# Moving the fill of the key operand's ones rows from the Vector engine to the GpSimd start-up sequence

A Trainium2 kernel in raw Bass, reviewed for correctness before it was run.

## The reference

~~~python
import numpy as np
import jax
import jax.numpy as jnp
def _softmax(x, axis=-1):
    return jax.nn.softmax(x, axis=axis)
def _gelu(x):
    return jax.nn.gelu(x, approximate=True)
def _silu(x):
    return jax.nn.silu(x)
def _sigmoid(x):
    return jax.nn.sigmoid(x)
def _layernorm(x, axis=-1, eps=1e-05):
    m = jnp.mean(x, axis=axis, keepdims=True)
    v = jnp.var(x, axis=axis, keepdims=True)
    return (x - m) / jnp.sqrt(v + eps)
def _scatter_add(tgt, idx, src, axis=0):
    return tgt.at[idx].add(src)
def _segment_sum(src, seg, n):
    return jax.ops.segment_sum(src, seg, n)
kernel_name = 'mk_prb_d1_jaxref_r4_0041d0'
def setup_inputs(seed: int=0):
    np.random.seed(seed)
    _w = jnp.asarray
    def _L0_attn_setup():
        import jax, jax.numpy as jnp
        import numpy as np
        D_MODEL = 256
        NUM_HEADS = 16
        HEAD_DIM = D_MODEL // NUM_HEADS
        key = jax.random.key(seed)
        ks = jax.random.split(key, 5)
        B, S = (1, 1024)
        scale = 0.02
        return {'x': jax.random.normal(ks[0], (B, S, D_MODEL), dtype=jnp.float32), 'w_q': jax.random.normal(ks[1], (D_MODEL, D_MODEL), dtype=jnp.float32) * scale, 'w_k': jax.random.normal(ks[2], (D_MODEL, D_MODEL), dtype=jnp.float32) * scale, 'w_v': jax.random.normal(ks[3], (D_MODEL, D_MODEL), dtype=jnp.float32) * scale, 'w_o': jax.random.normal(ks[4], (D_MODEL, D_MODEL), dtype=jnp.float32) * scale}
    _L0_attn_in = _L0_attn_setup()
    def _L0_ffn_setup():
        import jax, jax.numpy as jnp
        import numpy as np
        BLOCK = 32
        BETA = 4.0
        RANGE_SCALE = 0.5
        FP4_MAX = 6.0
        TINY = 1e-30
        def _fp4_round(a):
            e = jnp.clip(jnp.floor(jnp.log2(jnp.maximum(a, TINY))), 0.0, 2.0)
            step = jnp.exp2(e - 1.0)
            return jnp.round(a / step) * step
        def mxfp4_pseudo_quant(x, delta, block_size=BLOCK, beta=BETA, range_scale=RANGE_SCALE):
            shp = x.shape
            xb = x.reshape(-1, block_size)
            amax = jnp.max(jnp.abs(xb), axis=-1, keepdims=True)
            e = jnp.floor(jnp.log2(jnp.maximum(amax, TINY)))
            scale = jnp.where(amax > 0, jnp.exp2(e - 2.0), 1.0)
            d = range_scale * jnp.tanh(beta * delta)
            scale = scale * jnp.exp2(d)
            xs = xb / scale
            q = jnp.sign(xs) * _fp4_round(jnp.clip(jnp.abs(xs), 0.0, FP4_MAX))
            y = scale * (xs + jax.lax.stop_gradient(q - xs))
            return y.reshape(shp)
        key = jax.random.key(seed)
        ks = jax.random.split(key, 5)
        B, S, D_IN, D_OUT = (4, 2048, 256, 256)
        x = jax.random.normal(ks[0], (B, S, D_IN), dtype=jnp.float32)
        weight = jax.random.normal(ks[1], (D_OUT, D_IN), dtype=jnp.float32) * 0.02
        bias = jax.random.normal(ks[2], (D_OUT,), dtype=jnp.float32) * 0.02
        delta_w = jax.random.normal(ks[3], (D_OUT, D_IN // BLOCK), dtype=jnp.float32) * 0.01
        delta_act = jax.random.normal(ks[4], (1,), dtype=jnp.float32) * 0.01
        return {'x': x, 'weight': weight, 'bias': bias, 'delta_w': delta_w, 'delta_act': delta_act}
    _L0_ffn_in = _L0_ffn_setup()
    _d = {'L0_attn_x': _L0_attn_in['x'], 'L0_attn_w_q': _L0_attn_in['w_q'], 'L0_attn_w_k': _L0_attn_in['w_k'], 'L0_attn_w_v': _L0_attn_in['w_v'], 'L0_attn_w_o': _L0_attn_in['w_o'], 'L0_ffn_weight': _L0_ffn_in['weight'], 'L0_ffn_bias': _L0_ffn_in['bias'], 'L0_ffn_delta_w': _L0_ffn_in['delta_w'], 'L0_ffn_delta_act': _L0_ffn_in['delta_act']}
    _x0 = _d['L0_attn_x']
    _d['L0_attn_x'] = jax.random.normal(jax.random.fold_in(jax.random.key(seed), 1), (4, 2048, 256), dtype=_x0.dtype)
    del _x0
    return _d
def reference(L0_attn_x, L0_attn_w_q, L0_attn_w_k, L0_attn_w_v, L0_attn_w_o, L0_ffn_weight, L0_ffn_bias, L0_ffn_delta_w, L0_ffn_delta_act):
    def _L0_attn_ref(x, w_q, w_k, w_v, w_o):
        import jax, jax.numpy as jnp
        import numpy as np
        D_MODEL = 256
        NUM_HEADS = 16
        HEAD_DIM = D_MODEL // NUM_HEADS
        B, S, _ = x.shape
        q = x @ w_q.T
        k = x @ w_k.T
        v = x @ w_v.T
        q = q.reshape(B, S, NUM_HEADS, HEAD_DIM)
        k = k.reshape(B, S, NUM_HEADS, HEAD_DIM)
        v = v.reshape(B, S, NUM_HEADS, HEAD_DIM)
        scale = HEAD_DIM ** (-0.5)
        scores = jnp.einsum('bqhd,bkhd->bhqk', q, k) * scale
        weights = jax.nn.softmax(scores, axis=-1)
        out = jnp.einsum('bhqk,bkhd->bqhd', weights, v)
        concat = out.reshape(B, S, D_MODEL)
        return concat @ w_o.T
    def _L0_ffn_ref(x, weight, bias, delta_w, delta_act):
        import jax, jax.numpy as jnp
        import numpy as np
        BLOCK = 32
        BETA = 4.0
        RANGE_SCALE = 0.5
        FP4_MAX = 6.0
        TINY = 1e-30
        def _fp4_round(a):
            e = jnp.clip(jnp.floor(jnp.log2(jnp.maximum(a, TINY))), 0.0, 2.0)
            step = jnp.exp2(e - 1.0)
            return jnp.round(a / step) * step
        def mxfp4_pseudo_quant(x, delta, block_size=BLOCK, beta=BETA, range_scale=RANGE_SCALE):
            shp = x.shape
            xb = x.reshape(-1, block_size)
            amax = jnp.max(jnp.abs(xb), axis=-1, keepdims=True)
            e = jnp.floor(jnp.log2(jnp.maximum(amax, TINY)))
            scale = jnp.where(amax > 0, jnp.exp2(e - 2.0), 1.0)
            d = range_scale * jnp.tanh(beta * delta)
            scale = scale * jnp.exp2(d)
            xs = xb / scale
            q = jnp.sign(xs) * _fp4_round(jnp.clip(jnp.abs(xs), 0.0, FP4_MAX))
            y = scale * (xs + jax.lax.stop_gradient(q - xs))
            return y.reshape(shp)
        x_q = mxfp4_pseudo_quant(x, delta_act)
        w_q = mxfp4_pseudo_quant(weight, delta_w.reshape(-1, 1))
        return jnp.einsum('bsd,od->bso', x_q, w_q) + bias
    x = L0_attn_x
    xn = _layernorm(x, axis=-1)
    x = x + _L0_attn_ref(xn, L0_attn_w_q, L0_attn_w_k, L0_attn_w_v, L0_attn_w_o) + _L0_ffn_ref(xn, L0_ffn_weight, L0_ffn_bias, L0_ffn_delta_w, L0_ffn_delta_act)
    return x
_drawn_inputs = setup_inputs
def setup_inputs(seed=0):
    import zlib
    import numpy as np
    out = dict(_drawn_inputs(seed))
    spreads = {}
    factors = {'L0_attn_w_q': 8.0,
     'L0_attn_w_k': 8.0,
     'L0_attn_w_v': 8.0,
     'L0_attn_w_o': 8.0,
     'L0_ffn_bias': 12.967,
     'L0_ffn_delta_w': 31.44}
    for name, (base, spread) in spreads.items():
        noise = np.random.default_rng([zlib.crc32(name.encode()), seed]).standard_normal(out[name].shape)
        drawn = base * np.exp(spread * noise) if base else spread * noise
        out[name] = jnp.asarray(drawn.astype(out[name].dtype))
    for name, factor in factors.items():
        out[name] = (out[name] * factor).astype(out[name].dtype)
    return out
~~~

## The kernel before

This version passed the check below.

Parts that the change does not touch are left out, as marked.

~~~python
from contextlib import ExitStack
import numpy as np
import concourse.bass as bass
from concourse import mybir
F32 = mybir.dt.float32
BF16 = mybir.dt.bfloat16
I32 = mybir.dt.int32
ALU = mybir.AluOpType
ACT = mybir.ActivationFunctionType
AX = mybir.AxisListType
P = 128
B, S, D = 4, 2048, 256
H, HD = 16, 16
NG = B * H
KB = S // P
QC = 512
NJ = S // QC
KK = D // P
NCH = B * S // QC
TC = QC // P
CPB = S // QC
NBLK, BLK = 8, 32
EPS = 1e-5
TINY = 1e-30
FP4_MAX = 6.0
LN2 = float(np.log(2.0))
BETA, RANGE = 4.0, 0.5
SCALE = HD ** -0.5
EXP_MASK = 0x7F800000
ROUND = 1.5 * 2.0 ** 23
Q_PARTS = (0, 0, 1, 1, 0, 2)
K_PARTS = (0, 1, 0, 1, 2, 0)
NPR = len(Q_PARTS)
KR = NPR * HD
KS = KR + 3
SLOTS = 4
LEAD = 7
LOAD = 16 * (2 * NPR + 1)
VE = 2 * HD
def build(nc, x, wqkT, wvT, woT, weight, bias, delta_w, delta_act, out):
    xf_dram = x.rearrange("b s d -> (b s) d")
    out_flat = out.rearrange("b s d -> (b s) d")
    parts_dram = nc.dram_tensor("parts", [B, 2, 3, D, S], BF16).ap()
    values_dram = nc.dram_tensor("values", [B * H, P, KB * VE], F32).ap()
    shift_dram = nc.dram_tensor("shift", [3, S], BF16).ap()
    attn_dram = nc.dram_tensor("attn", [B * D, S], F32).ap()
    base_dram = nc.dram_tensor("base", [B * S, D], F32).ap()
    with ExitStack() as ctx:
        def sb(name, shape, dt=F32):
            return ctx.enter_context(nc.sbuf_tensor(name, shape, dt))
        def psum(name, shape):
            return ctx.enter_context(nc.psum_tensor(name, shape, F32))
        def sem(name):
            return ctx.enter_context(nc.semaphore(name))
# ... lines 55 to 85 left out
        qop = sb("qop", [P, SLOTS, S], BF16)
        kop = sb("kop", [P, SLOTS, S], BF16)
        vop = sb("vop", [P, SLOTS, KB, VE])
        probs = sb("probs", [P, 2, NJ, QC])
# ... lines 90 to 125 left out
        ps_xb = ps_x[:, 0:KK * P // 2].bitcast(BF16).rearrange("p (k t) -> p k t", k=KK)
        s_const = sem("consts_ready")
        s_wl = sem("projection_weights_loaded")
        s_w = sem("linear_weights_loaded")
        s_ones = sem("key_ones_ready")
        s_wd = sem("w_dve_step")
        s_wf = sem("w_factors_ready")
# ... lines 133 to 211 left out
        def _(sp):
# ... lines 213 to 221 left out
                             (act_scale[:, 0:1], delta_act.rearrange("(a n) -> a n", a=1).to_broadcast([P, 1])),
                             (wo[:], woT.rearrange("(k p) n -> p k n", p=P)),
                             (bias_b[:], bias.rearrange("(a n) -> a n", a=1).to_broadcast([P, D]))):
                sp.dma_start(dst, src).then_inc(s_w, 16)
            def load_head(b, h, s):
                for op, which, parts in ((qop, 0, Q_PARTS), (kop, 1, K_PARTS)):
                    for r, part in enumerate(parts):
                        sp.dma_start(op[r * HD:(r + 1) * HD, s, :],
                                     parts_dram[bass.ds(b, 1), which, part, bass.ds(h * HD, HD), :]
                                     .rearrange("b p t -> (b p) t")).then_inc(s_ld[s], 16)
                sp.dma_start(vop[:, s].rearrange("p k e -> p (k e)"),
                             values_dram[bass.ds(b * H + h, 1)].rearrange("g p e -> (g p) e")
                             ).then_inc(s_ld[s], 16)
            def batch(b, last):
                for c in range(CPB):
                    n = b * CPB + c
                    if not (last and c >= CPB - 2):
                        sp.wait_ge(s_xn, TC * (n + 1))
                        load_chunk(n + 2, c % 2)
                    for j in range(4):
                        sp.wait_ge(s_c3, 4 * n + j + 3)
                        half = (j % 2) * P
                        sp.dma_start(parts_dram[bass.ds(b, 1), j // 2, :, half:half + P, c * QC:(c + 1) * QC]
                                     .rearrange("b c p t -> p (b c) t"), split[:, j]).then_inc(s_pst[j], 16)
                    sp.wait_ge(s_ve, 2 * (n + 1))
                    sp.dma_start(values_dram[bass.ds(b * H, H), :, c * TC * VE:(c + 1) * TC * VE]
                                 .rearrange("h p e -> p h e"),
                                 vbuf[:, c % 2].rearrange("p h t e -> p h (t e)")).then_inc(s_vst[c % 2], 16)
                    if last:
                        load_head(0, c, c)
            batch(0, False)
            with sp.Fori(1, B - 1) as b:
                batch(b, False)
            for j in range(4):
                sp.wait_ge(s_pst[j], 16 * CPB)
            for p in range(2):
                sp.wait_ge(s_vst[p], 16 * CPB // 2)
            batch(B - 1, True)
            for j in range(4):
                sp.wait_ge(s_pst[j], 16 * NCH)
            for p in range(2):
                sp.wait_ge(s_vst[p], 16 * NCH // 2)
            def load_shift(g, s):
                sp.wait_ge(s_sh, g + 1)
                sp.dma_start(shift_dram.rearrange("c (t q) -> t c q", q=P), shift_parts[:]).then_inc(s_shd, 16)
                sp.wait_ge(s_shd, 16 * (g + 1))
                sp.dma_start(qop[KR:KS, s, :], shift_dram).then_inc(s_shl, 16)
            sp.dma_start(f_x[:, 0], xf_dram[0:P, :]).then_inc(s_fx[0], 16)
            load_shift(0, 0)
            def store_base(g):
                sp.wait_ge(s_fy, g + 1)
                sp.dma_start(base_dram[bass.ds(g * P, P), :], f_y[:]).then_inc(s_fys, 16)
            def store_attn(i, u, count):
                sp.wait_ge(s_on, 2 * count)
                row = (i // (H // SLOTS)) * D + (i % (H // SLOTS)) * (SLOTS * HD) + u * HD
                for j in range(NJ):
                    sp.dma_start(attn_dram[bass.ds(row, HD), j * QC:(j + 1) * QC],
                                 o_norm[32 * j:32 * j + HD, :]).then_inc(s_ost, 16)
            def head(i, u, finish, last):
                g = i * SLOTS + u
                if not (last and u == SLOTS - 1):
                    sp.wait_ge(s_fxn, g)
                    sp.wait_ge(s_fxb, g)
                    sp.dma_start(f_x[:, (u + 1) % 2], xf_dram[bass.ds((g + 1) * P, P), :]
                                 ).then_inc(s_fx[(u + 1) % 2], 16)
                before = i if u else i - 1
                up = (u - 1) % SLOTS
                first = isinstance(i, int) and i == 0 and u == 0
                if not first:
                    store_base(g - 1)
                    store_attn(before, up, g)
                if finish:
                    f = (i - H // SLOTS) * SLOTS + u
                    sp.wait_ge(s_ost, 4 * 16 * g)
                    sp.wait_ge(s_oy, f + 1)
                    sp.wait_ge(s_fys, 16 * (g + f))
                    batch_row = (i // (H // SLOTS) - 1) * D
                    col = (i % (H // SLOTS)) * (SLOTS * P) + u * P
                    sp.dma_start(a_tile[:], attn_dram[bass.ds(batch_row, D), bass.ds(col, P)]
                                 .rearrange("(k p) t -> p k t", p=P)).then_inc(s_al, 16)
                    sp.dma_start(y_tile[:], base_dram[bass.ds(f * P, P), :]).then_inc(s_al, 16)
                if not first and not (last and u > 0):
                    sp.wait_ge(s_pv, g)
                    nxt = before + 1
                    load_head(nxt // (H // SLOTS), (nxt % (H // SLOTS)) * SLOTS + up, up)
                if not (last and u == SLOTS - 1):
                    load_shift(g + 1, (u + 1) % SLOTS)
                if finish:
                    sp.wait_ge(s_oy, f + 2)
                    sp.dma_start(out_flat[bass.ds(f * P, P), :], o_tile[:]).then_inc(s_fys, 16)
            all_heads(head)(sp)
            store_base(NG - 1)
            store_attn(NG // SLOTS - 1, SLOTS - 1, NG)
            sp.wait_ge(s_ost, 4 * 16 * NG)
            sp.wait_ge(s_fys, 16 * (2 * NG - H))
            last_batch = B - 1
            sp.dma_start(a_tail[:], attn_dram[last_batch * D:B * D, :].rearrange("(k p) t -> p k t", p=P)
                         ).then_inc(s_tl, 16)
            sp.dma_start(y_tail[:], base_dram[last_batch * S:B * S, :].rearrange("(t p) d -> p t d", p=P)
                         ).then_inc(s_tl, 16)
            for c in range(KB // 4):
                sp.wait_ge(s_ty, 2 * (c + 1))
                sp.dma_start(out_flat[last_batch * S + c * 4 * P:last_batch * S + (c + 1) * 4 * P, :]
                             .rearrange("(t p) d -> p t d", p=P), o_tail[:, 4 * c:4 * c + 4]).then_inc(s_out, 16)
            sp.wait_ge(s_out, 16 * KB // 4)
        @block.gpsimd
        def _(pool):
            for k, m in enumerate((identf, identb)):
                pool.memset(m[:], 0.0).then_inc(s_const, 1)
                pool.wait_ge(s_const, 2 * k + 1)
                pool.affine_select(out=m[:], in_=m[:], compare_op=ALU.not_equal, fill=1.0, base=0,
                                   pattern=[[-1, P]], channel_multiplier=1).then_inc(s_const, 1)
            pool.memset(eps_col[:], EPS).then_inc(s_const, 1)
            pool.memset(o_quot[:], 0.0).then_inc(s_const, 1)
            pool.memset(vbuf[:], 1.0).then_inc(s_const, 1)
            pool.sem_inc(s_c3, 2)
            def batch(b, last):
                for c in range(CPB):
                    for j in range(4):
                        k = (b * CPB + c) * 4 + j
                        pool.wait_ge(s_c2, k + 1)
                        pool.tensor_tensor(split[:, j, 2], rest[:, j % 2], split[:, j, 1],
                                           ALU.subtract).then_inc(s_c3, 1)
            batch(0, False)
            with pool.Fori(1, B - 1) as b:
                batch(b, False)
            batch(B - 1, True)
            def divide(count):
                pool.wait_ge(s_oi, count)
                pool.wait_ge(s_on, 2 * (count - 1))
                pool.tensor_tensor(o_quot[:, :, 0:HD], o_turn[:, :, 0:HD],
                                   o_inv[:].unsqueeze(2).to_broadcast([P, QC // 32, HD]), ALU.mult
                                   ).then_inc(s_oq, 1)
            def head(i, u, finish, last):
                g = i * SLOTS + u
                blocks = "p (b e) -> p b e"
                steps = 3
                pool.wait_ge(s_fx[u % 2], 16 * (i * 2 + u // 2 + 1))
                pool.wait_ge(s_fy, g)
                pool.tensor_tensor(f_xb[:], f_x[:, u % 2], bias_b[:], ALU.add).then_inc(s_fxb, 1)
                if not (isinstance(g, int) and g == 0):
                    divide(g)
                pool.wait_ge(s_fiv, g + 1)
                pool.tensor_tensor(f_xs[:].rearrange(blocks, b=NBLK), f_xn[:].rearrange(blocks, b=NBLK),
                                   f_inv[:].unsqueeze(2).to_broadcast([P, NBLK, BLK]), ALU.mult).then_inc(s_fp, 1)
                pool.wait_ge(s_fm, g + 1)
                pool.tensor_tensor(f_u[:], f_xc[:], f_magc[:], ALU.add).then_inc(s_fp, 1)
                pool.wait_ge(s_fp, steps * g + 2)
                pool.tensor_tensor(f_q[:], f_u[:], f_magc[:], ALU.subtract).then_inc(s_fp, 1)
                pool.wait_ge(s_fp, steps * g + 3)
                pool.wait_ge(s_ft, g)
                pool.tensor_tensor(f_qs[:].rearrange(blocks, b=NBLK), f_q[:].rearrange(blocks, b=NBLK),
                                   f_p4[:].unsqueeze(2).to_broadcast([P, NBLK, BLK]), ALU.mult).then_inc(s_fq, 1)
            all_heads(head)(pool)
            divide(NG)
        @block.scalar
        def _(act):
            act.wait_ge(s_const, 7)
            def deviation(n):
                act.wait_ge(s_var, n + 1)
                act.activation(sd[:], mv[:, :, 1], ACT.Sqrt, bias=eps_col[:], scale=1.0).then_inc(s_sd, 1)
            def factors():
                act.wait_ge(s_w, 16 * 5)
                act.activation(act_scale[:, 1:2], act_scale[:, 0:1], ACT.Tanh, scale=BETA
                               ).then_inc(s_wr, 1)
                act.activation(w_fac[:], w_delta[:], ACT.Tanh, scale=BETA).then_inc(s_wr, 1)
                act.wait_ge(s_wr, 2)
                act.activation(act_scale[:, 2:3], act_scale[:, 1:2], ACT.Exp, scale=RANGE * LN2
                               ).then_inc(s_wf, 1)
                act.activation(w_scl[:], w_fac[:], ACT.Exp, scale=RANGE * LN2).then_inc(s_wf, 1)
            def copy_xT(n, par):
                act.wait_ge(s_tp, 2 * n + 1)
                act.activation(xT[:, par, 0], ps_m[:, 0, 0], ACT.Copy).then_inc(s_xT0, 1)
            deviation(0)
            copy_xT(0, 0)
            def batch(b, last):
                for c in range(CPB):
                    n = b * CPB + c
                    for j in range(4):
                        act.wait_ge(s_pj, 4 * n + j + 1)
                        act.wait_ge(s_pst[j], 16 * n)
                        act.activation(split[:, j, 0], ps_s[:, j % 2], ACT.Copy).then_inc(s_c1, 1)
                        if j == 0 and not (last and c == CPB - 1):
                            deviation(n + 1)
                    if not (last and c == CPB - 1):
                        act.wait_ge(s_tp, 2 * n + 3)
                        act.wait_ge(s_vp, 2 * n)
                        act.activation(xT[:, (c + 1) % 2, 0], ps_m[:, 0, 0], ACT.Copy).then_inc(s_xT0, 1)
                    act.wait_ge(s_vst[c % 2], 16 * (2 * b + c // 2))
                    for k in range(2):
                        act.wait_ge(s_vp, 2 * n + k + 1)
                        act.activation(vbuf[:, c % 2, :, 2 * k:2 * k + 2, 0:HD].rearrange("p h t d -> p t h d"),
                                       ps_m[:, 1, k].rearrange("p (t h d) -> p t h d", t=2, h=H),
                                       ACT.Copy).then_inc(s_ve, 1)
                    if isinstance(b, int) and b == 0 and c == 0:
                        factors()
            batch(0, False)
            with act.Fori(1, B - 1) as b:
                batch(b, False)
            batch(B - 1, True)
            act.sem_inc(s_pr, 2)
            def copy_values(count):
                act.wait_ge(s_pv, count)
                act.wait_ge(s_ot, 2 * (count - 1))
                act.activation(o_raw[:], ps_o[:], ACT.Copy).then_inc(s_or, 1)
            def head(i, u, finish, last):
                g = i * SLOTS + u
                n = 4 * KB * g
                for t in range(KB):
                    for j in range(NJ):
                        act.wait_ge(s_sc, n + NJ * t + j + 1)
                        act.activation(probs[:, t % 2, j], ps_s[:, j % 2], ACT.Exp,
                                       scale=SCALE).then_inc(s_pr, 1)
                        if t == 0 and j == 1:
                            act.wait_ge(s_fx[u % 2], 16 * (i * 2 + u // 2 + 1))
                            act.wait_ge(s_fxc, g)
                            act.activation(f_xn[:], f_x[:, u % 2], ACT.Identity,
                                           bias=stats[:, 1, bass.ds(g, 1)], scale=stats[:, 0, bass.ds(g, 1)]
                                           ).then_inc(s_fxn, 1)
                        if t == 0 and j == 3 and not (isinstance(g, int) and g == 0):
                            copy_values(g)
                    if t == 14:
                        act.wait_ge(s_ft, g + 1)
                        act.wait_ge(s_fmm, g)
                        act.activation(f_qT[:], ps_xb, ACT.Copy).then_inc(s_fqT, 1)
            all_heads(head)(act)
            copy_values(NG)
        @block.tensor
        def _(pe):
            pe.wait_ge(s_const, 2)
            def transpose_x(n, par):
                pe.wait_ge(s_xn, TC * (n + 1))
# ... lines 454 to 497 left out
            def row_scores(tau, s, tile, p, first=False):
                if not first:
                    pe.wait_ge(s_mx, 2 * tau + p - 1)
                for c in range(2):
                    mm = pe.matmul(ps_m[:, p, c], qop[0:KR, s, tile * P:(tile + 1) * P],
                                   kop[0:KR, s, (2 * p + c) * QC:(2 * p + c + 1) * QC], start=True, stop=True)
                mm.then_inc(s_ms, 1)
            def transpose_shift(g):
                pe.wait_ge(s_nm, g + 1)
                pe.transpose(ps_x[0:KB, 0:P], negmax[:], identf[:]).then_inc(s_nt, 1)
            pe.wait_ge(s_wp, 1)
            pe.wait_ge(s_ones, 1)
            for tau in range(KB + LEAD):
                if tau % KB == 0:
# ... lines 512 to 523 left out
            def head(i, u, finish, last):
# ... lines 525 to 529 left out
                def scores(t, j):
                    pe.wait_ge(s_pr, n + NJ * t + j + 1)
                    pe.matmul(ps_s[:, j % 2], kop[0:KS, u, t * P:(t + 1) * P], qop[0:KS, u, j * QC:(j + 1) * QC],
                              start=True, stop=True).then_inc(s_sc, 1)
                def maxima(t, p):
# ... lines 535 to 541 left out
                for t in range(KB):
# ... lines 543 to 547 left out
                    if t == 12 and finish:
                        pe.wait_ge(s_al, 32 * (g - H + 1))
                        if more:
                            pe.wait_ge(s_hd, 3 * (g + 1) + 2)
                        else:
                            pe.wait_ge(s_fy, g)
                        for k in range(KK):
                            mm = pe.matmul(ps_x[:, 0:D], a_tile[:, k], wo[:, k], start=(k == 0), stop=(k == KK - 1))
                        mm.then_inc(s_om, 1)
                    if t == 14:
                        pe.wait_ge(s_fq, g + 1)
                        if finish:
                            pe.wait_ge(s_oy, g - H + 2)
                        else:
                            pe.wait_ge(s_hd, 3 * (g + 1) + 2)
                        for k in range(KK):
# ... lines 564 to 576 left out
                    elif not (isinstance(g, int) and g == 0):
                        values(n - NJ * KB, KB - 1, (u - 1) % SLOTS)
                    scores(t, 2)
                    scores(t, 3)
                    maxima(t, 0)
                    maxima(t, 1)
            all_heads(head)(pe)
            values(NJ * KB * (NG - 1), KB - 1, SLOTS - 1)
            pe.wait_ge(s_tl, 32)
            pe.wait_ge(s_pr, NJ * KB * NG + 2)
            pe.wait_ge(s_mx, 2 * KB * NG)
            for c in range(KB // 2):
                if c >= 6:
                    pe.wait_ge(s_ty, c - 5)
                bank = (ps_m[:, 0, 0], ps_m[:, 0, 1], ps_m[:, 1, 0], ps_m[:, 1, 1], ps_s[:, 0], ps_s[:, 1])[c % 6]
                for t in range(2):
                    for k in range(KK):
                        tok = (2 * c + t) * P
                        mm = pe.matmul(bank[:, t * D:(t + 1) * D], a_tail[:, k, tok:tok + P], wo[:, k],
                                       start=(k == 0), stop=(k == KK - 1))
                mm.then_inc(s_tm, 1)
        @block.vector
        def _(dve):
            done = {}
            def step(s, ins, base=0):
                done[s.name] = done.get(s.name, 0) + 1
                ins.then_inc(s, 1)
                dve.wait_ge(s, base + done[s.name])
            dve.sem_inc(s_oy, 1)
            dve.sem_inc(s_r1, 2)
            blocks = "p o (b e) -> p (o b) e"
            flat = "p o b -> p (o b)"
            wide = [P, 2 * NBLK, BLK]
            def weight0():
                dve.wait_ge(s_w, 16 * 5)
                step(s_wd, dve.tensor_reduce(w_amax[:].rearrange(flat), w_raw[:].rearrange(blocks, b=NBLK), AX.X,
                                             ALU.max, apply_absolute_value=True))
                step(s_wd, dve.tensor_scalar(w_pow[:], w_amax[:], TINY, None, ALU.max))
                step(s_wd, dve.tensor_scalar(w_pow[:].bitcast(I32), w_pow[:].bitcast(I32), EXP_MASK, None,
                                             ALU.bitwise_and))
                dve.wait_ge(s_wf, 2)
                dve.tensor_scalar(act_scale[:, 3:4], act_scale[:, 2:3], 0.25, None, ALU.mult)
                step(s_wd, dve.scalar_tensor_tensor(w_scl[:], w_pow[:], 0.25, w_scl[:], ALU.mult, ALU.mult))
                step(s_wd, dve.reciprocal(w_inv[:], w_scl[:]))
            def weight1():
                step(s_wd, dve.tensor_tensor(w_xs[:].rearrange(blocks, b=NBLK), w_raw[:].rearrange(blocks, b=NBLK),
                                             w_inv[:].rearrange(flat).unsqueeze(2).to_broadcast(wide), ALU.mult))
                dve.tensor_scalar(w_xs[:], w_xs[:], FP4_MAX, -FP4_MAX, ALU.min, ALU.max).then_inc(s_wf, 1)
                dve.wait_ge(s_wf, 3)
                dve.tensor_scalar(w_mag[:].bitcast(I32), w_xs[:].bitcast(I32), EXP_MASK, None,
                                  ALU.bitwise_and).then_inc(s_wf, 1)
                dve.wait_ge(s_wf, 4)
                dve.tensor_scalar(w_mag[:], w_mag[:], 1.0, 0.5 * ROUND, ALU.max, ALU.mult).then_inc(s_wf, 1)
            def weight2():
                dve.wait_ge(s_wf, 5)
                step(s_wd, dve.tensor_tensor(w_xs[:], w_xs[:], w_mag[:], ALU.add))
                step(s_wd, dve.tensor_tensor(w_xs[:], w_xs[:], w_mag[:], ALU.subtract))
                step(s_wd, dve.scalar_tensor_tensor(w_xs[:].rearrange(blocks, b=NBLK), w_xs[:].rearrange(blocks, b=NBLK),
                                                    act_scale[:, 2:3],
                                                    w_scl[:].rearrange(flat).unsqueeze(2).to_broadcast(wide),
                                                    ALU.mult, ALU.mult))
            def weight3():
                dve.wait_ge(s_wt, 1)
                turned = ps_x[:].rearrange("p (k n) -> p k n", k=KK)
                step(s_wd, dve.tensor_copy(w_parts[:, 0], turned))
                step(s_wd, dve.tensor_tensor(w_rest[:], turned, w_parts[:, 0], ALU.subtract))
                step(s_wd, dve.tensor_copy(w_parts[:, 1], w_rest[:]))
                dve.tensor_tensor(w_parts[:, 2], w_rest[:], w_parts[:, 1], ALU.subtract).then_inc(s_wp, 1)
            def stats_of(n, par, loads):
                dve.wait_ge(s_xl[par], 16 * loads)
                for t in range(TC):
                    dve.bn_stats(bn[:, t], x_in[:, par, t]).then_inc(s_st, 1)
                dve.wait_ge(s_st, 10 * n + 4)
                dve.memset(held[:, 0:1], 0.0).then_inc(s_st, 1)
                for t in range(TC):
                    ins = dve.bn_aggr(mv[:, t], bn[:, t])
                    ins.then_inc(s_st, 1)
                dve.wait_ge(s_st, 10 * n + 9)
                dve.sem_inc(s_var, 1)
            def normalise(n, par):
                dve.wait_ge(s_sd, n + 1)
                dve.reciprocal(rstd4[:], sd[:]).then_inc(s_st, 1)
                dve.wait_ge(s_st, 10 * n + 10)
                dve.tensor_copy(stats[:, 0, bass.ds(n * TC, TC)], rstd4[:])
                dve.scalar_tensor_tensor(stats[:, 1, bass.ds(n * TC, TC)], mv[:, :, 0], -1.0, rstd4[:],
                                         ALU.mult, ALU.mult)
                for t in range(TC):
                    dve.tensor_scalar(xn[:, par, t], x_in[:, par, t], mv[:, t, 0:1], rstd4[:, t:t + 1],
                                      ALU.subtract, ALU.mult).then_inc(s_xn, 1)
                dve.wait_ge(s_xn, TC * (n + 1))
            stats_of(0, 0, 1)
            normalise(0, 0)
            dve.wait_ge(s_tp, 2)
            dve.tensor_copy(xT[:, 0, 1], ps_m[:, 0, 1]).then_inc(s_xT1, 1)
            def batch(b, last):
                for c in range(CPB):
                    n = b * CPB + c
                    more = not (last and c == CPB - 1)
                    if more:
                        stats_of(n + 1, (c + 1) % 2, 2 * b + (c + 1) // 2 + 1)
                    for j in range(4):
                        dve.wait_ge(s_c1, 4 * n + j + 1)
                        dve.wait_ge(s_c3, 4 * n + j + 1)
                        dve.tensor_tensor(rest[:, j % 2], ps_s[:, j % 2], split[:, j, 0], ALU.subtract
                                          ).then_inc(s_r1, 1)
                        dve.wait_ge(s_r1, 4 * n + j + 3)
                        dve.tensor_copy(split[:, j, 1], rest[:, j % 2]).then_inc(s_c2, 1)
                        if j == 1 and more:
                            dve.wait_ge(s_tp, 2 * n)
                            normalise(n + 1, (c + 1) % 2)
                    if more:
                        dve.wait_ge(s_tp, 2 * n + 4)
                        dve.wait_ge(s_vp, 2 * n)
                        dve.tensor_copy(xT[:, (c + 1) % 2, 1], ps_m[:, 0, 1]).then_inc(s_xT1, 1)
                    if isinstance(b, int) and b == 0:
                        if c == 0:
                            dve.memset(kop[KR:KS, :, :], 1.0).then_inc(s_ones, 1)
                        else:
                            (weight0, weight1, weight2)[c - 1]()
            batch(0, False)
            weight3()
            with dve.Fori(1, B - 1) as b:
                batch(b, False)
            batch(B - 1, True)
            def take_max(tau, par, tile, p):
                dve.wait_ge(s_ms, 2 * tau + p + 1)
                dve.tensor_reduce(maxes[:, par, tile, p:p + 1], ps_m[:, p], AX.XY, ALU.max).then_inc(s_mx, 1)
            def negate_max(g, par):
                dve.wait_ge(s_mx, 2 * KB * (g + 1))
                dve.wait_ge(s_nt, g)
                dve.tensor_reduce(negmax[:], maxes[:, par], AX.X, ALU.max, negate=True).then_inc(s_nm, 1)
            def split_shift(g):
                row = ps_x[0:KB, 0:P]
                dve.wait_ge(s_nt, g + 1)
                dve.wait_ge(s_shd, 16 * g)
                dve.tensor_copy(shift_parts[:, 0], row).then_inc(s_hd, 1)
                dve.wait_ge(s_hd, 3 * g + 1)
                dve.tensor_tensor(shift_rest[:], row, shift_parts[:, 0], ALU.subtract).then_inc(s_hd, 1)
            def split_rest(g):
                dve.wait_ge(s_hd, 3 * g + 2)
                dve.tensor_copy(shift_parts[:, 1], shift_rest[:]).then_inc(s_hd, 1)
                dve.wait_ge(s_hd, 3 * g + 3)
                dve.tensor_tensor(shift_parts[:, 2], shift_rest[:], shift_parts[:, 1], ALU.subtract
                                  ).then_inc(s_sh, 1)
            for tau in range(KB + LEAD):
                for p in range(2):
                    take_max(tau, (tau // KB) % 2, tau % KB, p)
                if tau == KB:
                    negate_max(0, 0)
                if tau == KB + 2:
                    split_shift(0)
                    split_rest(0)
            def turn(count, half):
                if half == 0:
                    dve.wait_ge(s_or, count)
                    dve.wait_ge(s_oq, count - 1)
                blocks = slice(half * QC // 64, (half + 1) * QC // 64)
                dve.transpose(o_turn[:, blocks].rearrange("p k r -> p (k r)"),
                              o_raw[:, half * QC // 2:(half + 1) * QC // 2]).then_inc(s_ot, 1)
            def invert(count):
                dve.wait_ge(s_ot, 2 * count)
                dve.reciprocal(o_inv[:], o_turn[:, :, HD]).then_inc(s_oi, 1)
            def turn_back(count, half):
                if half == 0:
                    dve.wait_ge(s_oq, count)
                    dve.wait_ge(s_ost, 4 * 16 * (count - 1))
                blocks = slice(half * QC // 64, (half + 1) * QC // 64)
                dve.transpose(o_norm[:, half * QC // 2:(half + 1) * QC // 2],
                              o_quot[:, blocks].rearrange("p k r -> p (k r)")).then_inc(s_on, 1)
            def head(i, u, finish, last):
                g = i * SLOTS + u
                ahead = {t: (a, tile) for t, a, tile in max_tiles(u, last)}
                st = 10 * NCH + 5 * g
                more = not (last and u == SLOTS - 1)
                before = not (isinstance(g, int) and g == 0)
                for t in range(KB):
                    for p in range(2):
                        if t in ahead:
                            a, tile = ahead[t]
                            take_max(KB * (g + a) + tile, (u + a) % 2, tile, p)
                    if t == 0:
                        dve.wait_ge(s_fxn, g + 1)
                        dve.wait_ge(s_fq, g)
                        dve.tensor_reduce(f_amax[:], f_xn[:].rearrange("p (b e) -> p b e", b=NBLK), AX.X, ALU.max,
                                          apply_absolute_value=True).then_inc(s_st, 1)
                    if t == 1:
                        if before:
                            turn(g, 0)
                        dve.wait_ge(s_st, st + 1)
                        dve.tensor_scalar(f_amax[:], f_amax[:], TINY, None, ALU.max).then_inc(s_st, 1)
                    if t == 2:
                        if before:
                            turn(g, 1)
                        dve.wait_ge(s_st, st + 2)
                        dve.tensor_scalar(f_pow[:].bitcast(I32), f_amax[:].bitcast(I32), EXP_MASK, None,
                                          ALU.bitwise_and).then_inc(s_st, 1)
                    if t == 3:
                        if before:
                            invert(g)
                        dve.wait_ge(s_st, st + 3)
                        dve.tensor_scalar(f_p4[:], f_pow[:], 0.25, None, ALU.mult).then_inc(s_st, 1)
                        dve.tensor_scalar(f_scl[:], f_pow[:], act_scale[:, 3:4], None, ALU.mult).then_inc(s_st, 1)
                    if t == 4:
                        dve.wait_ge(s_st, st + 5)
                        dve.reciprocal(f_inv[:], f_scl[:]).then_inc(s_fiv, 1)
                        if before:
                            turn_back(g, 0)
                    if t == 5 and before:
                        turn_back(g, 1)
                    if t == 6:
                        dve.wait_ge(s_fp, 3 * g + 1)
                        dve.tensor_scalar(f_xc[:], f_xs[:], FP4_MAX, -FP4_MAX, ALU.min, ALU.max).then_inc(s_fxc, 1)
                    if t == 7:
                        dve.wait_ge(s_fxc, g + 1)
                        dve.tensor_scalar(f_mag[:].bitcast(I32), f_xc[:].bitcast(I32), EXP_MASK, None,
                                          ALU.bitwise_and).then_inc(s_fmg, 1)
                    if t == KB - LEAD - 1 and more:
                        negate_max(g + 1, (u + 1) % 2)
                    if t == 9:
                        dve.wait_ge(s_fmg, g + 1)
                        dve.tensor_scalar(f_magc[:], f_mag[:], 1.0, 0.5 * ROUND, ALU.max, ALU.mult
                                          ).then_inc(s_fm, 1)
                    if t == KB - LEAD + 1 and more:
                        split_shift(g + 1)
                    if t == KB - LEAD + 2 and more:
                        split_rest(g + 1)
                    if t == 12 and finish:
                        f = g - H
                        dve.wait_ge(s_om, f + 1)
                        dve.wait_ge(s_fys, 16 * (g + f))
                        dve.tensor_tensor(o_tile[:], ps_x[:, 0:D], y_tile[:], ALU.add).then_inc(s_oy, 1)
                    if t == 15:
                        dve.wait_ge(s_fmm, g + 1)
                        dve.wait_ge(s_fxb, g + 1)
                        dve.wait_ge(s_fys, 16 * (2 * g - H + 1) if finish else 16 * g)
                        dve.tensor_tensor(f_y[:], ps_x[:, 0:D], f_xb[:], ALU.add).then_inc(s_fy, 1)
            all_heads(head)(dve)
# ... lines 814 to 824 left out
def kernel(L0_attn_x, L0_attn_w_q, L0_attn_w_k, L0_attn_w_v, L0_attn_w_o, L0_ffn_weight, L0_ffn_bias,
# ... lines 826 to 839 left out
    args = [nc.dram_tensor(n, a.shape, mybir.dt.from_np(a.dtype), kind="ExternalInput").ap()
            for n, a in arrays.items()]
    out = nc.dram_tensor("out", (B, S, D), F32, kind="ExternalOutput").ap()
# ... lines 843 to 846 left out
~~~

## The change

The score matmul contracts over `kop[0:KS]` and `qop[0:KS]`, where three extra key rows of ones add the three bf16 parts of the softmax shift carried by `qop`. The fill of those rows moves from the Vector engine's first projection chunk to GpSimd, beside the other constant fills. GpSimd waits for the earlier constants, fills the rows, signals `s_ones`, waits for that fill to land and then opens the `s_c3` pipeline. This takes a fill of 8192 elements per partition off the busier Vector queue.

~~~diff
--- before.py
+++ after.py
@@ -333,8 +333,11 @@
                                    pattern=[[-1, P]], channel_multiplier=1).then_inc(s_const, 1)
             pool.memset(eps_col[:], EPS).then_inc(s_const, 1)
             pool.memset(o_quot[:], 0.0).then_inc(s_const, 1)
             pool.memset(vbuf[:], 1.0).then_inc(s_const, 1)
+            pool.wait_ge(s_const, 7)
+            pool.memset(kop[KR:KS, :, :], 1.0).then_inc(s_ones, 1)
+            pool.wait_ge(s_ones, 1)
             pool.sem_inc(s_c3, 2)
             def batch(b, last):
                 for c in range(CPB):
                     for j in range(4):
@@ -688,11 +691,9 @@
                         dve.wait_ge(s_tp, 2 * n + 4)
                         dve.wait_ge(s_vp, 2 * n)
                         dve.tensor_copy(xT[:, (c + 1) % 2, 1], ps_m[:, 0, 1]).then_inc(s_xT1, 1)
                     if isinstance(b, int) and b == 0:
-                        if c == 0:
-                            dve.memset(kop[KR:KS, :, :], 1.0).then_inc(s_ones, 1)
-                        else:
+                        if c:
                             (weight0, weight1, weight2)[c - 1]()
             batch(0, False)
             weight3()
             with dve.Fori(1, B - 1) as b:
~~~

## The check

The check is the build for the chip, then a run in the instruction-level simulator with its race detector on. The run must end, and the outputs must be finite and agree with the reference within bounds. The ways it can end:

A. it passes
B. a data race: two accesses to the same memory (SBUF, PSUM or DRAM) that nothing orders, a PSUM bank conflict among them
C. a semaphore race: a wait that different increments can meet, or an increment or clear that is not ordered with a wait and can change what the wait sees
D. deadlock or hang: instructions wait on each other for ever, whether the build finds the cycle, the simulator stops, or the run times out
E. NaN or inf turns up in an output or on the way
F. wrong values: finite, but they differ from the reference by more than the check allows
G. a read of memory that was never written or still holds another tile's data, or an access out of bounds
H. the build refuses the kernel: no space, an operand or instruction that the hardware rules do not allow, or a check of the builder such as low-precision accumulation
I. the chip stops the program with an error

## The review, before the run

**The moved write and its readers.** `KR` is 6 * 16 = 96 and `KS` is 99. The fill covers partitions 96 to 98 with 4 * 2048 bf16 elements each.

- The reader of these rows is `scores`, through `kop[0:KS, u, ...]` on the Tensor engine. That engine runs `pe.wait_ge(s_ones, 1)` before the first row-score loop, hence before any head.
- The increment is attached to the memset itself, so it marks completion. The rows are written once and all four slots are covered, so no slot is read unwritten.
- `row_scores` reads only `kop[0:KR]`.

**Other writers of `kop`.** `load_head` writes `op[r * HD:(r + 1) * HD, s, :]` for r from 0 to 5, which is partitions 0 to 95. These are disjoint from the fill.

Even a detector that ignored partitions would find an order. SP waits on `s_c3` at `4 * n + j + 3`, which is 3 for the first store. GpSimd's initial 2 cannot meet it, so it needs the first GpSimd subtract, which comes after `pool.wait_ge(s_ones, 1)`. The first `load_head` is in the last batch, far behind that.

**Counts on `s_const`.** The two identities give 4, `eps_col` 5, `o_quot` 6 and `vbuf` 7. The new `pool.wait_ge(s_const, 7)` asks for exactly what GpSimd has already issued, so it cannot block. The new memset does not touch `s_const`, so ScalarE's wait for 7 and the Tensor engine's wait for 2 keep their meaning.

**Counts on `s_ones`.** There was one increment before, on the Vector engine, and there is one now, on GpSimd. The deleted Vector line is the only other increment shown. Both waits ask for 1 and only one increment can meet them.

**Deadlock.** `pool.sem_inc(s_c3, 2)` now comes after the fill. The Vector engine's first `s_c3` wait, `s_c3 >= 1`, is delayed by the fill. Everything GpSimd waits for before that point is its own work, so no cycle can form. The totals on `s_c3` do not change.

**Order lost on the Vector side.** `s_ones` used to tell the Tensor engine also that the Vector engine had passed chunk 0. That order might have covered something else. The preceding line `pe.wait_ge(s_wp, 1)` closes this, because `s_wp` is raised at the end of `weight3`, after the whole of `batch(0, False)`.

Vector instructions that followed the old memset do not lean on it. Chunks in the `Fori` batches run the same sequence with no memset there, and `stats_of` and `normalise` carry their own waits.

**Branch edit.** `if c:` runs `weight0`, `weight1` and `weight2` for c = 1, 2, 3, as the old `else` did. c = 0 now does nothing, and index -1 is never reached. The `done` counters in `step` did not include `s_ones`, so the later waits on `s_wd` are unaffected.

**Hardware rules.** The operand is in SBUF, starts at partition 96 and has three partitions and a contiguous free range. The same engine already fills a 128-partition bf16 identity and the larger-rank `vbuf`. The Trainium skill's "GPSIMD Engine Reference" lists memset among GpSimd's operations and bars only PSUM, which is not involved. It also warns that consecutive GpSimd instructions do not order its cores against each other. No GpSimd instruction reads `kop`, and the explicit waits cover completion anyway.

**Early use of the memory.** The fill now lands earlier than before. This would matter only if `kop` shared bytes with a start-up buffer. It is its own `sb` allocation in the open `ExitStack`. The old fill ran while the projection buffers and loaded weights were live, so a view shared with them would already have been damaged.

**Numerics.** The value 1.0 is exact in bf16, and the same bytes are written as before.

**Least trusted place.** The new position of `pool.sem_inc(s_c3, 2)` deserves the least trust, since the Vector engine and SP both wait on that semaphore. The arithmetic above closes it. The allocation lines left out carry the remaining doubt.

Chances: A 95%, B 1.5%, C 0.5%, D 0.5%, E 0.3%, F 0.7%, G 0.5%, H 0.8%, I 0.2%.

Forecast: A

## The result

The version passed the check.

## An earlier try

An earlier version of this change failed with a data race:

~~~text
RaceCondition: Serialization hazard (Pool instruction with Q7 core 0 writing SBUF partitions 96-111 then Pool instruction with Q7 core 6 writing SBUF partitions 96-111): the earlier instruction is Pool instruction #13 and engine Pool is only synchronized with Pool instructions through #12 when the current instruction issues; two Q7 cores both reading, or both writing, the same 16 SBUF partitions at the same time can corrupt data and hang the Pool engine (seen on trn2 hardware). Make the Pool engine wait for the earlier instruction's completion before it issues the current one.
Earlier instruction:
I-1627 :  PL Memset wait:S[consts_ready]>=7 out=[dt.bfloat16@kop_set+786432:[[8192, 3], [1, 8192]]] mode=Const constant=16256  update:S[key_ones_ready]++1
Current instruction:
I-1630 :  PL TensorTensor wait:S[second_part_ready]>=1 out=[dt.bfloat16@split_set+1024:[[6144, 128], [1, 512]]] in=[dt.float32@rest_set:[[1024, 128], [1, 512]], dt.bfloat16@split_set+512:[[6144, 128], [1, 512]]] op=AluOpType.subtract  update:S[third_part_ready]++1
~~~

From that version to this one:

~~~diff
--- before.py
+++ after.py
@@ -330,18 +330,19 @@
                 pool.memset(m[:], 0.0).then_inc(s_const, 1)
                 pool.wait_ge(s_const, 2 * k + 1)
                 pool.affine_select(out=m[:], in_=m[:], compare_op=ALU.not_equal, fill=1.0, base=0,
                                    pattern=[[-1, P]], channel_multiplier=1).then_inc(s_const, 1)
             pool.memset(eps_col[:], EPS).then_inc(s_const, 1)
             pool.memset(o_quot[:], 0.0).then_inc(s_const, 1)
             pool.memset(vbuf[:], 1.0).then_inc(s_const, 1)
             pool.wait_ge(s_const, 7)
             pool.memset(kop[KR:KS, :, :], 1.0).then_inc(s_ones, 1)
+            pool.wait_ge(s_ones, 1)
             pool.sem_inc(s_c3, 2)
             def batch(b, last):
                 for c in range(CPB):
                     for j in range(4):
                         k = (b * CPB + c) * 4 + j
                         pool.wait_ge(s_c2, k + 1)
                         pool.tensor_tensor(split[:, j, 2], rest[:, j % 2], split[:, j, 1],
                                            ALU.subtract).then_inc(s_c3, 1)
             batch(0, False)
~~~

## Which parts matter

Each of these was run through the same check:

- the change without its part at lines 337 to 337 (from `pool.sem_inc(s_c3, 2)`) of the kernel before: deadlocked ("DeadlockException: Deadlock detected! / simulate(): machine quiescent with 22 timeline(s) still parked — deadlock: /   core 0 I-14315: parked on SemWait { wait: SyncWait { sync_type: semaphore, id: 135, ant_name: Some("row_scores_ready"), wait_mode: sem_ge_imm, wait_value: Some(1), wait_reg: None }, receive_overhead_ns: 7 }")
- the change without its part at lines 692 to 694 (from `if c == 0:`) of the kernel before: passed the check

## Why

**The riskiest place is GpSimd against itself.** The moved fill writes partitions 96 to 98, since `KR` is 96 and `KS` is 99. The next GpSimd engine instruction is the first `pool.tensor_tensor(split[:, j, 2], ...)`, over 128 partitions.

The two write different buffers, so no byte is shared. The tool's complaint about the earlier try is about cores: "Q7 core 0 writing SBUF partitions 96-111 then Pool instruction with Q7 core 6 writing SBUF partitions 96-111". A plausible reading is that the fill's work is dealt out from its start partition, so core 0 takes partition 96. The message shows the assignment but not the rule behind it.

**What orders the pair.** `pool.wait_ge(s_ones, 1)` makes GpSimd wait for the fill's own completion increment before it issues anything further. The earlier try differs from this version by that line alone, and it failed. The line is therefore needed, and with it the check passes.

**Why the other waits did not help.** In the earlier try the subtract already waited on `second_part_ready`, which the Vector engine raises after its own `s_c3` wait. That chain starts at `pool.sem_inc(s_c3, 2)`. Program order put this increment after the fill, but it did not carry the fill's completion. The message says so: the engine "is only synchronized with Pool instructions through #12", and the fill is #13.

**The other side of the fill.** `pool.memset(vbuf[:], 1.0)` comes just before it. By the same reading, a fill over all partitions followed by one from partition 96 would put two cores on 96-111. `pool.wait_ge(s_const, 7)` closes that pair, because `vbuf` raises the seventh increment. This wait was already in the earlier try, and a version without it was not run.

**The signal to the Tensor engine.** With the added GpSimd lines left out, nothing raises `s_ones` and the run deadlocks. In the Tensor engine's code, `pe.wait_ge(s_ones, 1)` stands before the first `row_scores`, whose `mm.then_inc(s_ms, 1)` comes later. In the Vector engine's code, `weight3`, which raises `s_wp`, comes before the first `take_max`.

So the Vector engine gets past `weight3` and waits in `take_max` for `s_ms` to reach 1. The Tensor engine has not produced that, because it waits on `s_ones` for an increment that does not exist. The parked wait on `row_scores_ready` with value 1 fits this, though the line that names `s_ms` is not shown.

**The removed Vector fill.** Keeping both fills also passed, so its removal is not needed for correctness. The order of the two writes can be read off. The Vector engine's first `s_c3` wait is met by `pool.sem_inc(s_c3, 2)`, which follows `pool.wait_ge(s_ones, 1)`. Only GpSimd's increment can meet that wait, because the Vector fill comes after it. The Tensor engine is held beyond both fills by `pe.wait_ge(s_wp, 1)`.

**The loads into `kop`.** `load_head` writes partitions 0 to 95, disjoint from the fill.

**Not settled.** No run shows whether the two cores would have overlapped in time. The detector reports missing order. Whether the change saves time is not shown.

## On a chip

The tool message says the core overlap can corrupt data and hang the Pool engine and was seen on trn2 hardware, but no chip run of this version is shown. That the wait holds on a chip rests on the Trainium skill's "GPSIMD Engine Reference", which states that an instruction completes only when all eight cores are done and its writes have landed, and that completion gates only what waits on its semaphore. Nothing shown measures that page's rule for this fill.

## The review in hindsight

The forecast was right. The deciding step was reading the GpSimd queue against the warning that consecutive instructions do not order its cores, and closing it with "the explicit waits cover completion anyway". Both sides of the fill are in fact closed by those waits.

There is a real flaw in the same passage. "No GpSimd instruction reads `kop`" is offered as a first reason, and it does not answer the hazard. The earlier try had no such reader either, and it failed on two writes to different buffers in the same 16 partitions. Had `pool.wait_ge(s_ones, 1)` been missing, that sentence would have cleared a faulty version.

Where the review names `pool.wait_ge(s_const, 7)`, it says only that it "cannot block", and not which pair it protects. It put the least trust in the position of `pool.sem_inc(s_c3, 2)`, while the line that separates this version from the failed try is the wait just above it.

The code hinted at this before any run. GpSimd waits on its own fill although nothing after it in that queue touches `kop`, and the fill starts at partition 96 while its neighbour covers all 128. The exact core assignment came only from the tool message: the Trainium skill's "GPSIMD Engine Reference", which gives each core its own sixteen partitions, would put core 6 on 96-111 in both instructions.

The argument that `s_wp` keeps the order formerly given by the Vector engine's `s_ones` was sound, and the run with both fills agrees with it.

## What to carry to other kernels

When an instruction moves onto GpSimd, compare its partition range with those of the GpSimd instructions before and after it, even when they touch different buffers. A semaphore increment issued after the fill, or a chain through another engine that starts there, did not count as that wait. If the move carries a signal, check that exactly the needed increment still exists, since dropping it deadlocked here.
